# A change to a kernel

A Trainium2 kernel in raw Bass for eight cores. Each change is traced through the code before it is run; then its result is given, and at the end why.

## The inputs

From the reference program:

~~~python
kernel_name = 'mk_sandwich_d1_jaxref_2048_9138f5'
~~~

The reference program's inputs, by name, type and shape, before any split over the cores:

~~~text
L0_attn_hidden_states: float32 [4, 2048, 2048]
L0_attn_wq_a: float32 [2048, 64]
L0_attn_q_a_norm_w: float32 [64]
L0_attn_wq_b: float32 [64, 2048]
L0_attn_wkv_a: float32 [2048, 128]
L0_attn_kv_a_norm_w: float32 [64]
L0_attn_wkv_b: float32 [64, 2048]
L0_attn_wo: float32 [1024, 2048]
L0_ffn_W: float32 [2048, 2048]
L0_ffn_b: float32 [2048]
L0_ffn_lora_A: float32 [8, 16, 2048]
L0_ffn_lora_B: float32 [8, 2048, 16]
L0_ffn_gate_w: float32 [8, 2048]
L0_ffn_gate_b: float32 [8]
~~~

## The kernel

This version passes the check below. Parts that the changes do not touch are left out, as marked.

~~~python
import contextlib
import math
import numpy as np
import concourse.bass as bass
import concourse.mybir as mybir
from concourse.bass_utils import run_bass_kernel_spmd
F32 = mybir.dt.float32
BF16 = mybir.dt.bfloat16
AF = mybir.ActivationFunctionType
ALU = mybir.AluOpType
AX = mybir.AxisListType
D = 2048
SEQ = 2048
NB = 4
NH = 16
# ... lines 16 to 21 stand in the diff
ACT_PRJ = [9 * (rt + 1) if rt < RT_O else 9 * RT_O + 5 * (rt - RT_O + 1) for rt in range(RT_F)]
def _yarn_cos_sin(seq_len=SEQ, dim=64):
    ROPE_BASE, FACTOR = 10000.0, 40.0
    BETA_FAST, BETA_SLOW = 32.0, 1.0
    ORIG_MAX, MSCALE = 4096, 0.707
    def mscale(scale, m=1.0):
        if scale <= 1:
            return 1.0
        return 0.1 * m * math.log(scale) + 1.0
    exponents = np.arange(0, dim, 2, dtype=np.float64) / dim
# ... lines 32 to 39 left out
    ramp = np.clip((np.arange(dim // 2, dtype=np.float64) - low) / (high - low), 0.0, 1.0)
    inv_freq = freq_inter * ramp + freq_extra * (1.0 - ramp)
    t = np.arange(seq_len, dtype=np.float64)
    freqs = np.outer(t, inv_freq)
    msc = mscale(FACTOR, MSCALE) / mscale(FACTOR, 0.0)
    emb = np.concatenate([freqs, freqs], axis=-1)
    cos = (np.cos(emb) * msc).astype(np.float32).T
    sin = (np.sin(emb) * msc).astype(np.float32).T
# ... lines 48 to 50 left out
_PERM = np.arange(64).reshape(32, 2).T.reshape(64).copy()
_PERM_ROT = _PERM[(np.arange(64) + 32) % 64].copy()
class Ev:
    def __init__(self, st, nc, name):
        self.sem = st.enter_context(nc.semaphore(name))
        self.n = 0
    def after(self, inst):
        inst.then_inc(self.sem, 1)
        self.n += 1
        return self.n
def build_full():
    nc = bass.Bass("TRN2", target_bir_lowering=False)
    def din(name, shape):
# ... lines 64 to 73 stand in the diff
    agw_d = din("agw", [D, 136])
    bcat_d = din("bcat", [128, D])
    brow_d = din("brow", [1, D])
    gateb_d = din("gateb", [128, 8])
    cosk_d = din("cosk", [64, SEQ])
# ... lines 79 to 85 stand in the diff
        E = ST.enter_context
        def sem(name):
            return E(nc.semaphore(name))
        def sb(st, name, shape, dt=BF16):
# ... lines 90 to 96 stand in the diff
        kvnw_b = sb(ST, "kvnw_b", [64, 1], F32)
        eps_b = sb(ST, "eps_b", [128, 1], F32)
        eps_r = sb(ST, "eps_r", [128, 1], F32)
        st6b = [sb(ST, f"st6b{i}", [128, 24], F32) for i in range(2)]
        mvb = [sb(ST, f"mvb{i}", [128, 2], F32) for i in range(2)]
        rstdb = [sb(ST, f"rstdb{i}", [128, 1], F32) for i in range(2)]
        Wt_sb = [sb(ST, f"Wt{t}", [128, D]) for t in range(8)]
        wo_b = sb(ST, "wo_b", [128, 8 * D])
        woL = [sb(ST, f"woL{p}", [128, NQ]) for p in range(8)]
        ST12 = contextlib.ExitStack()
        cT = sb(ST12, "cT", [128, SEQ])
        rqT = sb(ST12, "rqT", [64, NQ])
# ... lines 109 to 115 stand in the diff
        wkvbv_b = sb(ST1, "wkvbv_b", [64, NH * 64])
        xtmp = [sb(ST1, f"xtmp{i}", [128, D], F32) for i in range(3)]
        lnb = [sb(ST1, f"lnb{i}", [128, D]) for i in range(2)]
        slab = [sb(ST1, f"slab{i}", [128, D]) for i in range(2)]
        prj = [sb(ST1, f"prj{i}", [128, 192]) for i in range(2)]
        sqs = [sb(ST1, f"sqs{i}", [128, 64], F32) for i in range(2)]
# ... lines 122 to 125 left out
        kpF = sb(ST1, "kpF", [64, SEQ])
        krx = sb(ST1, "krx", [64, SEQ])
        psP = ST1.enter_context(nc.psum_tensor("psP", [128, 1024], F32))
        psC = ST1.enter_context(nc.psum_tensor("psC", [128, 512], F32))
        psQ = ST1.enter_context(nc.psum_tensor("psQ", [128, 512], F32))
        psV = [ST1.enter_context(nc.psum_tensor(f"psV{i}", [128, 1024], F32)) for i in range(2)]
# ... lines 132 to 148 stand in the diff
        lnT2 = [sb(ST, f"lnT2_{q}", [128, D]) for q in range(RT_O)]
        xaT = sb(ST, "xaT", [128, RT_O * 128])
        agw_b = sb(ST, "agw_b", [128, RT_F * 136])
        st6c = [sb(ST, f"st6c{i}", [128, 24], F32) for i in range(2)]
        mvc = [sb(ST, f"mvc{i}", [128, 2], F32) for i in range(2)]
        rstdc = [sb(ST, f"rstdc{i}", [128, 1], F32) for i in range(2)]
# ... lines 155 to 174 left out
        psW = [STw.enter_context(nc.psum_tensor(f"psW{i}", [128, 2048], F32)) for i in range(2)]
        STw.close()
        STt = contextlib.ExitStack()
        psT2 = [STt.enter_context(nc.psum_tensor(f"psT2{i}", [128, 1024], F32)) for i in range(2)]
        psA2 = [STt.enter_context(nc.psum_tensor(f"psA2_{i}", [128, 512], F32)) for i in range(2)]
        psXT = STt.enter_context(nc.psum_tensor("psXT", [128, 512], F32))
# ... lines 181 to 187 stand in the diff
        d_wt = [sem(f"d_wt{t}") for t in range(RT_F)]
        d_xre = [sem(f"d_xre{i}") for i in range(2)]
        d_xmid = [sem(f"d_xmid{i}") for i in range(2)]
        d_xr2 = [sem(f"d_xr2{i}") for i in range(2)]
        d_out = [sem(f"d_out{i}") for i in range(2)]
        p_eps, p_V1 = sem("p_eps"), sem("p_V1")
        v_wq, v_stat, v_nb, v_slab = sem("v_wq"), sem("v_stat"), sem("v_nb"), sem("v_slab")
# ... lines 195 to 204 stand in the diff
        v_e2, a_e2, v_xaw, t_XT, v_xaT = sem("v_e2"), sem("a_e2"), sem("v_xaw"), sem("t_XT"), sem("v_xaT")
        t_F, v_mvf, a_rf, v_out = sem("t_F"), sem("v_mvf"), sem("a_rf"), sem("v_out")
        vs = Ev(ST, nc, "v_self")
        as_ = Ev(ST, nc, "a_self")
        blk = E(nc.Block())
        @blk.sync
        def _sync(sp):
            for dst, src in ((qnw_b, qnw_d), (kvnw_b, kvnw_d), (gateb_b, gateb_d)):
                sp.dma_start(out=dst[:, :], in_=src[:, :]).then_inc(d_small, 16)
            for rt in range(RT_F):
                if rt >= 3:
# ... lines 216 to 222 stand in the diff
                    sp.wait_ge(a_ln2, q - 1)
                sp.dma_start(out=xre[q % 2][:, :],
                             in_=x_full[q * 128:(q + 1) * 128, :]).then_inc(d_xre[q % 2], 16)
            for q in range(RT_O):
                sp.wait_ge(d_xmid[q % 2], 16 * (q // 2 + 1))
                if q < 2:
                    sp.wait_ge(d_xmid[q % 2], 16 * (RT_O // 2))
                    sp.wait_ge(a_ln2, RT_O)
                else:
                    sp.wait_ge(d_out[q % 2], 16 * (q // 2))
                sp.dma_start(out=xre[q % 2][:, :],
                             in_=xmid_d[q * 128:(q + 1) * 128, :]).then_inc(d_xr2[q % 2], 16)
        @blk.gpsimd
# ... lines 236 to 249 stand in the diff
            for rt in range(RT_F):
                pl.memset(Vsb[rt][:, :], 1.0).then_inc(p_V1, 1)
            pl.wait_ge(v_rope, 1)
            pl.dma_start(out=wo_b[:, :].rearrange("p (t c) -> p t c", c=D),
                         in_=wo_d.rearrange("(t p) c -> p t c", p=128)).then_inc(d_wo, 16)
# ... lines 255 to 261 stand in the diff
            pl.dma_start(out=agw_b[:, :].rearrange("p (t c) -> p t c", c=136),
                         in_=agw_d.rearrange("(t p) c -> p t c", p=128)).then_inc(d_agw, 16)
            for q in range(RT_O):
                pl.wait_ge(v_res, q + 1)
                pl.dma_start(out=xmid_d[q * 128:(q + 1) * 128, :],
                             in_=xre[q % 2][:, :]).then_inc(d_xmid[q % 2], 16)
            pl.wait_ge(t_T2, 4 * RT_O)
            pl.dma_start(out=bcat_b[:, :], in_=bcat_d[:, :]).then_inc(d_bcat, 16)
            for q in range(RT_O):
                pl.wait_ge(v_out, q + 1)
                pl.dma_start(out=out_d[q * 128:(q + 1) * 128, :],
                             in_=xre[q % 2][:, :]).then_inc(d_out[q % 2], 16)
            pl.wait_ge(d_out[0], 16 * (RT_O // 2))
            pl.wait_ge(d_out[1], 16 * (RT_O // 2))
        @blk.tensor
        def _tensor(te):
            def transposes(rt):
                i2 = rt % 2
                te.wait_ge(a_ln, rt + 1)
                for bi in range(4):
                    half = bi % 2
                    if half == 0 and 2 * rt + bi // 2 >= 1:
                        te.wait_ge(a_slab, 2 * rt + bi // 2)
                    if half == 1 and 2 * rt + bi // 2 >= 1:
                        te.wait_ge(v_slab, 2 * rt + bi // 2)
                    for t in range(4):
                        tt = bi * 4 + t
                        mm = te.matmul(psP[:, half * 512 + t * 128:half * 512 + (t + 1) * 128],
                                       lnb[i2][:, tt * 128:(tt + 1) * 128], ident_b[:, :],
                                       start=True, stop=True)
                    mm.then_inc(t_T, 1)
            def project(rt):
# ... lines 294 to 296 left out
                for g in range(4):
# ... lines 298 to 301 left out
                    for t in range(g * 4, (g + 1) * 4):
                        mm = te.matmul(psC[:, 0:192], slab[i2][:, t * 128:(t + 1) * 128],
                                       wqkva_b[:, t * 192:(t + 1) * 192], start=(t == 0),
                                       stop=(t == RT_F - 1), skip_group_check=True)
                mm.then_inc(t_C, 1)
            def flip(rt):
# ... lines 308 to 311 left out
                mm = te.matmul(psQ[:, 0:128], prj[i2][:, 0:128], ident_b[:, :], start=True, stop=True)
                if rt < RT_O:
                    mm = te.matmul(psQ[0:64, 128:256], prj[i2][:, 128:192], ident_b[:, :],
                                   start=True, stop=True)
                mm.then_inc(t_P, 1)
            def values(rt):
                pv = psV[rt % 2]
                te.wait_ge(v_ct, rt + 1)
                if rt >= 2:
                    te.wait_ge(a_V, rt - 1)
                te.matmul(pv[:, 0:512], cT[0:64, rt * 128:(rt + 1) * 128], wkvbv_b[:, 0:512],
# ... lines 323 to 331 stand in the diff
                    project(rt - 1)
                if rt >= 2:
# ... lines 334 to 339 stand in the diff
            flip(RT_F - 2)
            values(RT_F - 3)
# ... lines 342 to 429 stand in the diff
                    te.wait_ge(v_res, q - 1)
                for p in range(8):
                    for c in range(4):
                        mm = te.matmul(psW[q % 2][:, c * 512:(c + 1) * 512],
                                       woL[p][:, q * 128:(q + 1) * 128],
                                       wo_b[:, p * D + c * 512:p * D + (c + 1) * 512],
                                       start=(p == 0), stop=(p == 7), skip_group_check=True)
                mm.then_inc(t_W, 1)
            def flip2(q, bi):
# ... lines 439 to 444 left out
                for t in range(4):
                    tt = bi * 4 + t
                    half = bi // 2
                    mm = te.matmul(psT2[bi % 2][:, half * 512 + t * 128:half * 512 + (t + 1) * 128],
                                   ln2b[q][:, tt * 128:(tt + 1) * 128], ident_b[:, :],
                                   start=True, stop=True)
                mm.then_inc(t_T2, 1)
            def gate(q):
                if q >= 2:
                    te.wait_ge(v_xaw, q - 1)
                for g in range(4):
# ... lines 456 to 459 left out
                    for t in range(g * 4, (g + 1) * 4):
                        mm = te.matmul(psA2[q % 2][:, 0:136], lnT2[q][:, t * 128:(t + 1) * 128],
                                       agw_b[:, t * 136:(t + 1) * 136], start=(t == 0),
                                       stop=(t == RT_F - 1), skip_group_check=True)
                mm.then_inc(t_A, 1)
            def flip_xa(q):
# ... lines 466 to 468 left out
                te.matmul(psXT[:, 0:128], xaw[q % 2][:, :], ident_b[:, :], start=True,
# ... lines 470 to 489 left out
            for q in range(RT_O):
                if q >= 2:
                    te.wait_ge(v_out, q - 1)
                for t in range(RT_F):
                    if q == 0:
                        te.wait_ge(d_wt[t], 16)
                    for c in range(4):
                        te.matmul(psF[q % 2][:, c * 512:(c + 1) * 512],
                                  lnT2[q][:, t * 128:(t + 1) * 128],
                                  Wt_sb[t][:, c * 512:(c + 1) * 512], start=(t == 0), stop=False,
                                  skip_group_check=True)
                if q == 0:
                    te.wait_ge(d_bcat, 16)
                for c in range(4):
                    te.matmul(psF[q % 2][:, c * 512:(c + 1) * 512], xaT[:, q * 128:(q + 1) * 128],
                              bcat_b[:, c * 512:(c + 1) * 512], start=False, stop=False,
                              skip_group_check=True)
                for c in range(4):
                    mm = te.matmul(psF[q % 2][:, c * 512:(c + 1) * 512], ones_b[0:1, :],
                                   brow_b[0:1, c * 512:(c + 1) * 512], start=False, stop=True,
                                   skip_group_check=True)
                mm.then_inc(t_F, 1)
        @blk.scalar
        def _scalar(ac):
            def ln_apply(rt):
# ... lines 515 to 519 left out
                ac.activation(rstd[i2][:, :], rstd[i2][:, :], AF.Exp,
                              scale=-0.5).then_inc(a_rstd, 1)
# ... lines 522 to 524 left out
                ac.activation(lnb[i2][:, :], xtmp[rt % 3][:, :], AF.Identity,
                              bias=nbias[i2][:, 0:1], scale=rstd[i2][:, 0:1]).then_inc(a_ln, 1)
            def slab_out(rt, bi):
# ... lines 528 to 531 left out
                ac.activation(slab[i2][:, bi * 512:(bi + 1) * 512],
                              psP[:, 0:512], AF.Identity).then_inc(a_slab, 1)
            def rms(dst, col, src, i2):
                n = as_.after(ac.activation(sqs[i2][:, :], src, AF.Square,
                                            accum_out=rstd[col][:, 0:1]))
                ac.wait_ge(as_.sem, n)
                n = as_.after(ac.activation(rstd[col][:, :], rstd[col][:, :], AF.Ln,
                                            scale=1.0 / 64.0, bias=eps_r[:, 0:1]))
                ac.wait_ge(as_.sem, n)
                n = as_.after(ac.activation(rstd[col][:, :], rstd[col][:, :], AF.Exp, scale=-0.5))
                ac.wait_ge(as_.sem, n)
                return as_.after(ac.activation(dst, src, AF.Identity, scale=rstd[col][:, 0:1]))
            def norms(rt):
# ... lines 545 to 549 left out
                n = as_.after(ac.activation(prj[i2][:, 64:128], psC[:, 64:128], AF.Identity))
# ... lines 551 to 553 left out
            def values_out(rt):
                ac.wait_ge(t_V, rt + 1)
                ac.activation(Vsb[rt][:, :].rearrange("p (h c) -> p h c", c=65)[:, :, 0:64],
                              psV[rt % 2][:, 0:1024].rearrange("p (h c) -> p h c", c=64),
                              AF.Identity).then_inc(a_V, 1)
# ... lines 559 to 566 left out
                    norms(rt - 1)
                if rt == 3:
                    ac.wait_ge(p_V1, RT_F)
                if rt >= 3:
                    values_out(rt - 3)
            norms(RT_F - 1)
# ... lines 573 to 591 stand in the diff
                n = as_.after(ac.activation(rstdb[qb][:, :], mvb[qb][:, 1:2], AF.Ln,
                                            bias=eps_b[:, 0:1]))
                ac.wait_ge(as_.sem, n)
                ac.activation(rstdb[qb][:, :], rstdb[qb][:, :], AF.Exp, scale=-0.5).then_inc(a_rb, 1)
                ac.wait_ge(v_mvc, q + 1)
                n = as_.after(ac.activation(rstdc[qb][:, :], mvc[qb][:, 1:2], AF.Ln,
                                            bias=eps_b[:, 0:1]))
                ac.wait_ge(as_.sem, n)
                ac.activation(rstdc[qb][:, :], rstdc[qb][:, :], AF.Exp, scale=-0.5).then_inc(a_rc, 1)
                ac.wait_ge(v_nbc, q + 1)
                ac.activation(ln2b[q][:, :], xre[qb][:, :], AF.Identity, bias=nbc[qb][:, 0:1],
                              scale=rstdc[qb][:, 0:1]).then_inc(a_ln2, 1)
            def flip2_out(q, bi):
                ac.wait_ge(t_T2, 4 * q + bi + 1)
                half = bi // 2
                ac.activation(lnT2[q][:, bi * 512:(bi + 1) * 512],
                              psT2[0][:, half * 512:(half + 1) * 512], AF.Identity).then_inc(a_ev, 1)
            def gate_exp(q):
                ac.wait_ge(v_e2, q + 1)
                ac.activation(e2s[:, :], e2s[:, :], AF.Exp).then_inc(a_e2, 1)
# ... lines 612 to 617 left out
            for q in range(RT_O):
                qb = q % 2
                ac.wait_ge(v_mvf, q + 1)
                n = as_.after(ac.activation(rstdb[qb][:, :], mvb[qb][:, 1:2], AF.Ln,
                                            bias=eps_b[:, 0:1]))
                ac.wait_ge(as_.sem, n)
                ac.activation(rstdb[qb][:, :], rstdb[qb][:, :], AF.Exp, scale=-0.5).then_inc(a_rf, 1)
        @blk.vector
# ... lines 626 to 632 stand in the diff
                ve.wait_ge(d_x[rt % 3], 16 * (rt // 3 + 1))
                for i in range(4):
                    n = vs.after(ve.bn_stats(st6[i2][:, i * 6:(i + 1) * 6],
                                             xtmp[rt % 3][:, i * 512:(i + 1) * 512]))
                ve.wait_ge(vs.sem, n)
                if rt >= 2:
                    ve.wait_ge(a_lnrs, rt - 1)
                ve.bn_aggr(mv[i2][:, :], st6[i2][:, :]).then_inc(v_stat, 1)
            def ln_bias(rt):
# ... lines 642 to 645 left out
                ve.scalar_tensor_tensor(nbias[i2][:, :], mv[i2][:, 0:1], -1.0, rstd[i2][:, :],
                                        ALU.mult, ALU.mult).then_inc(v_nb, 1)
# ... lines 648 to 654 left out
            def latents(rt):
                ve.wait_ge(t_P, rt + 1)
                cols = slice(rt * 128, (rt + 1) * 128)
                if rt < RT_O:
                    ve.tensor_copy(rqT[:, cols], psQ[0:64, 128:256])
                ve.tensor_copy(kpF[:, cols], psQ[64:128, 0:128])
                ve.tensor_scalar(cT[0:64, cols], psQ[0:64, 0:128], kvnw_b[:, 0:1], None,
                                 ALU.mult).then_inc(v_ct, 1)
            ln_stats(0)
            ln_bias(0)
# ... lines 665 to 670 stand in the diff
                    ln_bias(rt + 1)
                if rt >= 2:
                    latents(rt - 2)
            latents(RT_F - 2)
            latents(RT_F - 1)
            ve.wait_ge(v_ct, RT_F)
            ve.wait_ge(d_rope, 32)
            ve.tensor_copy(krx[0:32, :], kpF[32:64, :])
            n = vs.after(ve.tensor_copy(krx[32:64, :], kpF[0:32, :]))
            ve.wait_ge(vs.sem, n)
            ve.tensor_tensor(krx[:, :], krx[:, :], sink_b[:, :], ALU.mult)
            n = vs.after(ve.tensor_tensor(kpF[:, :], kpF[:, :], cosk_b[:, :], ALU.mult))
# ... lines 683 to 743 stand in the diff
                for i in range(4):
                    n = vs.after(ve.bn_stats(st6b[qb][:, i * 6:(i + 1) * 6],
                                             psW[qb][:, i * 512:(i + 1) * 512]))
                ve.wait_ge(vs.sem, n)
                ve.bn_aggr(mvb[qb][:, :], st6b[qb][:, :]).then_inc(v_mvb, 1)
                ve.wait_ge(v_mvb, q + 1)
                ve.wait_ge(a_rb, q + 1)
                n = vs.after(ve.tensor_scalar(psW[qb][:, :], psW[qb][:, :], mvb[qb][:, 0:1],
                                              rstdb[qb][:, 0:1], ALU.subtract, op1=ALU.mult))
                ve.wait_ge(vs.sem, n)
                ve.wait_ge(d_xre[qb], 16 * (q // 2 + 1))
                ve.tensor_tensor(xre[qb][:, :], xre[qb][:, :], psW[qb][:, :],
                                 ALU.add).then_inc(v_res, 1)
                ve.wait_ge(v_res, q + 1)
                for i in range(4):
                    n = vs.after(ve.bn_stats(st6c[qb][:, i * 6:(i + 1) * 6],
# ... lines 760 to 763 left out
                ve.scalar_tensor_tensor(nbc[qb][:, :], mvc[qb][:, 0:1], -1.0, rstdc[qb][:, :],
                                        ALU.mult, ALU.mult).then_inc(v_nbc, 1)
            def flip2_out(q, bi):
                ve.wait_ge(t_T2, 4 * q + bi + 1)
                half = bi // 2
                ve.tensor_copy(lnT2[q][:, bi * 512:(bi + 1) * 512],
                               psT2[1][:, half * 512:(half + 1) * 512]).then_inc(v_ev, 1)
            def gate_a(q):
                ve.wait_ge(t_A, q + 1)
                n = vs.after(ve.tensor_tensor(lg[:, :], psA2[q % 2][:, 128:136], gateb_b[:, :],
                                              ALU.add))
                ve.wait_ge(vs.sem, n)
            def gate_m1(q):
                n = vs.after(ve.reduce_max(m1[:, :], lg[:, :], axis=AX.X))
                ve.wait_ge(vs.sem, n)
            def gate_l2(q):
                n = vs.after(ve.tensor_scalar(msk1[:, :], lg[:, :], m1[:, 0:1], None, ALU.is_ge))
                ve.wait_ge(vs.sem, n)
                n = vs.after(ve.scalar_tensor_tensor(l2t[:, :], msk1[:, :], -1e9, lg[:, :], ALU.mult,
                                                     ALU.add))
                ve.wait_ge(vs.sem, n)
            def gate_w(q):
                n = vs.after(ve.reduce_max(m2[:, :], l2t[:, :], axis=AX.X))
# ... lines 787 to 790 left out
                n = vs.after(ve.tensor_scalar(g1[:, :], e2s[:, :], 1.0, None, ALU.add))
                ve.wait_ge(vs.sem, n)
                n = vs.after(ve.reciprocal(g1[:, :], g1[:, :]))
                ve.wait_ge(vs.sem, n)
                ve.tensor_tensor(g2[:, :], e2s[:, :], g1[:, :], ALU.mult)
                n = vs.after(ve.tensor_scalar(w8[:, :], msk1[:, :], g1[:, 0:1], None, ALU.mult))
                ve.wait_ge(vs.sem, n)
                n = vs.after(ve.scalar_tensor_tensor(w8[:, :], msk2[:, :], g2[:, 0:1], w8[:, :],
                                                     ALU.mult, ALU.add))
                ve.wait_ge(vs.sem, n)
                n = vs.after(ve.tensor_copy(w128[:, :].rearrange("p (a b) -> p a b", a=8),
                                            bass.AP(w8, 0, [[8, 128], [1, 8], [0, 16]])))
# ... lines 803 to 805 left out
                ve.tensor_tensor(xaw[q % 2][:, :], psA2[q % 2][:, 0:128], w128[:, :],
                                 ALU.mult).then_inc(v_xaw, 1)
# ... lines 808 to 829 left out
            for q in range(RT_O):
                qb = q % 2
                ve.wait_ge(t_F, q + 1)
                for i in range(4):
                    n = vs.after(ve.bn_stats(st6b[qb][:, i * 6:(i + 1) * 6],
# ... lines 835 to 839 left out
                n = vs.after(ve.tensor_scalar(psF[qb][:, :], psF[qb][:, :], mvb[qb][:, 0:1],
                                              rstdb[qb][:, 0:1], ALU.subtract, op1=ALU.mult))
                ve.wait_ge(vs.sem, n)
                ve.wait_ge(d_xr2[qb], 16 * (q // 2 + 1))
                ve.tensor_tensor(xre[qb][:, :], xre[qb][:, :], psF[qb][:, :],
                                 ALU.add).then_inc(v_out, 1)
    return nc
def make_in_maps(ins):
    hs = np.ascontiguousarray(np.asarray(ins["L0_attn_hidden_states"], dtype=np.float32))
    wq_a = np.asarray(ins["L0_attn_wq_a"], dtype=np.float32)
    qnw = np.asarray(ins["L0_attn_q_a_norm_w"], dtype=np.float32)
    wq_b = np.asarray(ins["L0_attn_wq_b"], dtype=np.float32)
    wkv_a = np.asarray(ins["L0_attn_wkv_a"], dtype=np.float32)
    kvnw = np.asarray(ins["L0_attn_kv_a_norm_w"], dtype=np.float32)
    wkv_b = np.asarray(ins["L0_attn_wkv_b"], dtype=np.float32)
    wo = np.asarray(ins["L0_attn_wo"], dtype=np.float32)
    W = np.asarray(ins["L0_ffn_W"], dtype=np.float32)
    bffn = np.asarray(ins["L0_ffn_b"], dtype=np.float32)
    lora_A = np.asarray(ins["L0_ffn_lora_A"], dtype=np.float32)
    lora_B = np.asarray(ins["L0_ffn_lora_B"], dtype=np.float32)
    gate_w = np.asarray(ins["L0_ffn_gate_w"], dtype=np.float32)
# ... lines 861 to 877 stand in the diff
    agw = np.concatenate([lora_A.transpose(2, 0, 1).reshape(D, 128), gate_w.T],
                         axis=1)
    bcat = np.ascontiguousarray(lora_B.transpose(0, 2, 1).reshape(128, D))
    wt = np.ascontiguousarray(W.T)
    shared = dict(
# ... lines 883 to 894 stand in the diff
        b, half = c // 2, c % 2
        order = np.arange(SEQ) if half == 0 else np.r_[NQ:SEQ, 0:NQ]
        m = dict(shared)
        m["x_full"] = np.ascontiguousarray(hs[b][order])
        m["cosk"] = np.ascontiguousarray(cosk[:, order])
# ... lines 900 to 902 left out
def kernel(**ins):
# ... lines 904 to 906 left out
    out = np.empty((NB, SEQ, D), np.float32)
    for c in range(8):
        b, half = c // 2, c % 2
        out[b, half * NQ:(half + 1) * NQ, :] = np.asarray(res.results[c]["out"])
    return out
~~~

## The check

Each version is built for the chip and then run in the instruction-level simulator with its race detector on. The run must end, and the outputs must be finite and agree with the reference within bounds. A version can fail by a data race, a semaphore race, a deadlock, NaN or inf, wrong values, a read of memory that it has not written, or a refusal by the build. The simulator fills memory that was never written with NaN and refuses most reads of bytes that still belong to an earlier tile.

## Change 1, to the kernel above

~~~diff
--- before.py
+++ after.py
@@ -16,6 +16,8 @@
 RT_F = 16
 RT_O = 8
 NQ = 1024
+NE = 6
+LAG = 3
 SCALE = 128.0 ** -0.5
 EPS_LN = 1e-5
 EPS_RMS = 1e-6
@@ -64,10 +66,11 @@
         return nc.dram_tensor(name, shape, F32, kind="ExternalInput").ap()
     x_full = din("x_full", [SEQ, D])
     wqkva_d = din("wqkva", [D, 192])
-    wqbaug_d = din("wqbaug", [64, NH * 192])
+    wqbaug_d = din("wqbaug", [64, NH * 128])
     qnw_d = din("qnw", [64, 1])
     kvnw_d = din("kvnw", [64, 1])
-    ktwt_d = din("ktwt", [128, NH * 128])
+    wqnt_d = din("wqnt", [64, NH * 64])
+    wknt_d = din("wknt", [64, NH * 64])
     wkvbv_d = din("wkvbv", [64, NH * 64])
     wo_d = din("wo", [NH * 64, D])
     wt_d = din("wt", [D, D])
@@ -79,7 +82,6 @@
     sink_d = din("sink", [64, SEQ])
     ident_d = din("ident", [128, 128])
     ones_d = din("ones1", [1, 128])
-    sel_d = din("sel8", [8, 512])
     out_d = nc.dram_tensor("out", [NQ, D], F32, kind="ExternalOutput").ap()
     xmid_d = nc.dram_tensor("xmid", [NQ, D], F32, kind="Internal").ap()
     with contextlib.ExitStack() as ST:
@@ -90,7 +92,7 @@
             return st.enter_context(nc.sbuf_tensor(name, shape, dt))
         ident_b = sb(ST, "ident_b", [128, 128])
         ones_b = sb(ST, "ones_b", [1, 128])
-        sel_b = sb(ST, "sel_b", [8, 512])
+        ones_f = sb(ST, "ones_f", [65, 1], F32)
         brow_b = sb(ST, "brow_b", [1, D])
         gateb_b = sb(ST, "gateb_b", [128, 8], F32)
         qnw_b = sb(ST, "qnw_b", [64, 1], F32)
@@ -109,7 +111,8 @@
         Vsb = [sb(ST12, f"V{rt}", [128, 1040]) for rt in range(RT_F)]
         cosk_b = sb(ST12, "cosk_b", [64, SEQ])
         sink_b = sb(ST12, "sink_b", [64, SEQ])
-        ktwt_b = sb(ST12, "ktwt_b", [128, NH * 128])
+        wqnt_b = sb(ST12, "wqnt_b", [64, NH * 64])
+        wknt_b = sb(ST12, "wknt_b", [64, NH * 64])
         wqbaug_b = sb(ST12, "wqbaug_b", [64, NH * 192])
         ST1 = contextlib.ExitStack()
         wqkva_b = sb(ST1, "wqkva_b", [128, RT_F * 192])
@@ -132,17 +135,14 @@
         ST1.close()
         ST2 = contextlib.ExitStack()
         QX = [sb(ST2, f"QX{i}", [128, NQ]) for i in range(2)]
-        QT = [sb(ST2, f"QT{i}", [128, NQ]) for i in range(2)]
-        eS = [sb(ST2, f"eS{i}", [128, NQ]) for i in range(5)]
-        den_r = sb(ST2, "den_r", [1, NQ])
+        eS = [sb(ST2, f"eS{i}", [128, NQ]) for i in range(NE)]
+        O_s = sb(ST2, "O_s", [65, NQ], F32)
         recT_b = sb(ST2, "recT_b", [128, 8])
-        rec8_b = sb(ST2, "rec8_b", [8, 128])
-        recB = sb(ST2, "recB", [64, NQ])
         u_s = sb(ST2, "u_s", [64, 512], F32)
         t_s = sb(ST2, "t_s", [64, 512], F32)
         psS = [ST2.enter_context(nc.psum_tensor(f"psS{i}", [128, 1024], F32)) for i in range(2)]
-        psO = ST2.enter_context(nc.psum_tensor("psO", [128, 1024], F32))
-        psPr = ST2.enter_context(nc.psum_tensor("psPr", [128, 1024], F32))
+        psO = [ST2.enter_context(nc.psum_tensor(f"psO{i}", [128, 512], F32)) for i in range(3)]
+        psPr = ST2.enter_context(nc.psum_tensor("psPr", [128, 512], F32))
         ST2.close()
         ST12.close()
         xre = [sb(ST, f"xre{i}", [128, D], F32) for i in range(2)]
@@ -181,7 +181,7 @@
         STt.close()
         psF = [ST.enter_context(nc.psum_tensor(f"psF{i}", [128, 2048], F32)) for i in range(2)]
         d_small, d_rope, d_wq = sem("d_small"), sem("d_rope"), sem("d_wq")
-        d_ktwt, d_wkvbv, d_ident = sem("d_ktwt"), sem("d_wkvbv"), sem("d_ident")
+        d_wqk, d_wkvbv, d_ident = sem("d_wqk"), sem("d_wkvbv"), sem("d_ident")
         d_rows, d_wqkva = sem("d_rows"), sem("d_wqkva")
         d_x = [sem(f"d_x{i}") for i in range(3)]
         d_wo, d_agw, d_bcat = sem("d_wo"), sem("d_agw"), sem("d_bcat")
@@ -195,10 +195,10 @@
         a_lnrs, a_rstd, a_ln, a_slab = sem("a_lnrs"), sem("a_rstd"), sem("a_ln"), sem("a_slab")
         t_T, t_C, t_P, t_V = sem("t_T"), sem("t_C"), sem("t_P"), sem("t_V")
         v_ct, a_V, v_rope = sem("v_ct"), sem("a_V"), sem("v_rope")
-        t_S, t_O, t_Q, t_QX = sem("t_S"), sem("t_O"), sem("t_Q"), sem("t_QX")
-        t_den, t_r8, t_BC = sem("t_den"), sem("t_r8"), sem("t_BC")
-        a_exp, a_den = sem("a_exp"), sem("a_den")
-        v_qt, v_qx, v_rec, v_rec8, v_wol = sem("v_qt"), sem("v_qx"), sem("v_rec"), sem("v_rec8"), sem("v_wol")
+        t_wqk, v_wqk, p_one = sem("t_wqk"), sem("v_wqk"), sem("p_one")
+        t_S, t_O, t_Qa, t_Qb = sem("t_S"), sem("t_O"), sem("t_Qa"), sem("t_Qb")
+        t_den, t_BC, a_exp = sem("t_den"), sem("t_BC"), sem("a_exp")
+        v_qa, v_qx, v_oev, v_rec, v_wol = sem("v_qa"), sem("v_qx"), sem("v_oev"), sem("v_rec"), sem("v_wol")
         t_W, v_mvb, a_rb, v_res, v_mvc, a_rc = sem("t_W"), sem("v_mvb"), sem("a_rb"), sem("v_res"), sem("v_mvc"), sem("a_rc")
         v_nbc, a_ln2 = sem("v_nbc"), sem("a_ln2")
         t_T2, a_ev, v_ev, t_A = sem("t_T2"), sem("a_ev"), sem("v_ev"), sem("t_A")
@@ -216,7 +216,7 @@
                     sp.wait_ge(a_ln, rt - 2)
                 sp.dma_start(out=xtmp[rt % 3][:, :],
                              in_=x_full[rt * 128:(rt + 1) * 128, :]).then_inc(d_x[rt % 3], 16)
-            sp.wait_ge(v_wol, NH)
+            sp.wait_ge(v_wol, 2 * NH)
             for q in range(RT_O):
                 if q >= 2:
                     sp.wait_ge(d_xmid[q % 2], 16 * (q // 2))
@@ -236,14 +236,16 @@
         def _pool(pl):
             pl.dma_start(out=cosk_b[:, :], in_=cosk_d[:, :]).then_inc(d_rope, 16)
             pl.dma_start(out=sink_b[:, :], in_=sink_d[:, :]).then_inc(d_rope, 16)
-            pl.dma_start(out=wqbaug_b[:, :], in_=wqbaug_d[:, :]).then_inc(d_wq, 16)
-            pl.dma_start(out=ktwt_b[:, :], in_=ktwt_d[:, :]).then_inc(d_ktwt, 16)
+            pl.dma_start(out=wqbaug_b[:, :].rearrange("p (h c) -> p h c", c=192)[:, :, 64:192],
+                         in_=wqbaug_d.rearrange("p (h c) -> p h c", c=128)).then_inc(d_wq, 16)
+            pl.dma_start(out=wqnt_b[:, :], in_=wqnt_d[:, :]).then_inc(d_wqk, 16)
+            pl.dma_start(out=wknt_b[:, :], in_=wknt_d[:, :]).then_inc(d_wqk, 16)
             pl.dma_start(out=wkvbv_b[:, :], in_=wkvbv_d[:, :]).then_inc(d_wkvbv, 16)
             pl.memset(eps_b[:, :], EPS_LN).then_inc(p_eps, 1)
             pl.memset(eps_r[:, :], EPS_RMS).then_inc(p_eps, 1)
+            pl.memset(ones_f[:, :], 1.0).then_inc(p_one, 1)
             pl.dma_start(out=ident_b[:, :], in_=ident_d[:, :]).then_inc(d_ident, 16)
             pl.dma_start(out=ones_b[:, :], in_=ones_d[:, :]).then_inc(d_rows, 16)
-            pl.dma_start(out=sel_b[:, :], in_=sel_d[:, :]).then_inc(d_rows, 16)
             pl.dma_start(out=brow_b[:, :], in_=brow_d[:, :]).then_inc(d_rows, 16)
             pl.dma_start(out=wqkva_b[:, :].rearrange("p (t c) -> p t c", c=192),
                          in_=wqkva_d.rearrange("(t p) c -> p t c", p=128)).then_inc(d_wqkva, 16)
@@ -255,7 +257,7 @@
             for t in range(8):
                 pl.dma_start(out=Wt_sb[t][:, :],
                              in_=wt_d[t * 128:(t + 1) * 128, :]).then_inc(d_wt[t], 16)
-            pl.wait_ge(v_wol, NH)
+            pl.wait_ge(v_wol, 2 * NH)
             for t in range(8, RT_F):
                 pl.dma_start(out=Wt_sb[t][:, :],
                              in_=wt_d[t * 128:(t + 1) * 128, :]).then_inc(d_wt[t], 16)
@@ -323,9 +325,17 @@
                           start=True, stop=True)
                 te.matmul(pv[:, 512:1024], cT[0:64, rt * 128:(rt + 1) * 128], wkvbv_b[:, 512:1024],
                           start=True, stop=True).then_inc(t_V, 1)
+            def merge_qk():
+                te.wait_ge(d_wqk, 32)
+                for h in range(NH):
+                    mm = te.matmul(psV[0][0:64, h * 64:(h + 1) * 64], wqnt_b[:, h * 64:(h + 1) * 64],
+                                   wknt_b[:, h * 64:(h + 1) * 64], start=True, stop=True)
+                mm.then_inc(t_wqk, 1)
             te.wait_ge(d_ident, 16)
             for rt in range(RT_F):
                 transposes(rt)
+                if rt == 0:
+                    merge_qk()
                 if rt == 1:
                     te.wait_ge(d_wqkva, 16)
                 if rt >= 1:
@@ -334,6 +344,7 @@
                     flip(rt - 2)
                 if rt == 3:
                     te.wait_ge(d_wkvbv, 16)
+                    te.wait_ge(v_wqk, 1)
                 if rt >= 3:
                     values(rt - 3)
             project(RT_F - 1)
@@ -342,88 +353,101 @@
             flip(RT_F - 1)
             values(RT_F - 2)
             values(RT_F - 1)
-            def head_q(h, c):
+            def query_a(h, c):
+                mm = te.matmul(psPr[:, :], wqbaug_b[:, h * 192:h * 192 + 128],
+                               rqT[:, c * 512:(c + 1) * 512], start=True, stop=True)
                 if c == 1:
-                    te.wait_ge(v_qt, 2 * h + 1)
-                elif h >= 2:
-                    te.wait_ge(v_wol, h - 1)
-                te.matmul(psPr[:, 0:512], wqbaug_b[:, h * 192:h * 192 + 128],
-                          rqT[:, c * 512:(c + 1) * 512], start=True, stop=True)
-                te.matmul(psPr[0:64, 512:1024], wqbaug_b[:, h * 192 + 128:h * 192 + 192],
-                          rqT[:, c * 512:(c + 1) * 512], start=True, stop=True).then_inc(t_Q, 1)
-            def head_qx(h):
-                te.wait_ge(v_qt, 2 * h + 2)
-                for c in range(2):
-                    te.matmul(psPr[:, c * 512:(c + 1) * 512], ktwt_b[:, h * 128:(h + 1) * 128],
-                              QT[h % 2][:, c * 512:(c + 1) * 512], start=True,
-                              stop=True).then_inc(t_QX, 1)
+                    mm._wait_ge(v_qx, 2 * h + 1)
+                elif h == 1:
+                    mm._wait_ge(v_qx, 2)
+                elif h >= 3:
+                    mm._wait_ge(v_wol, 2 * (h - 2))
+                elif h == 2:
+                    mm._wait_ge(v_qx, 4)
+                mm.then_inc(t_Qa, 1)
+            def query_b(h, c):
+                te.matmul(psPr[0:64, :], wqbaug_b[:, h * 192 + 128:h * 192 + 192],
+                          rqT[:, c * 512:(c + 1) * 512], start=True,
+                          stop=True).then_inc(t_Qb, 1)._wait_ge(v_qa, 2 * h + c + 1)
             def den_flip(h):
-                te.wait_ge(a_den, h + 1)
-                te.wait_ge(v_qx, 2 * min(h + 2, NH))
+                te.wait_ge(v_oev, 2 * h + 2)
+                if h + 2 < NH:
+                    te.wait_ge(v_qx, 2 * (h + 2) + 2)
+                else:
+                    te.wait_ge(v_wol, 2 * h)
                 for c in range(8):
-                    mm = te.matmul(psPr[:, c:c + 1], den_r[0:1, c * 128:(c + 1) * 128],
-                                   ones_b[0:1, 0:1], start=True, stop=True)
+                    mm = te.matmul(psPr[:, c:c + 1], O_s[64:65, c * 128:(c + 1) * 128],
+                                   ones_f[64:65, 0:1], start=True, stop=True)
                 mm.then_inc(t_den, 1)
-            def rec_flip(h):
-                te.wait_ge(v_rec, h + 1)
-                te.matmul(psPr[0:8, 128:256], recT_b[:, :], ident_b[:, :], start=True,
-                          stop=True).then_inc(t_r8, 1)
-            def rec_spread(h):
-                te.wait_ge(v_rec8, h + 1)
-                for c in range(8):
-                    mm = te.matmul(psPr[0:64, c * 128:(c + 1) * 128], sel_b[0:8, c * 64:(c + 1) * 64],
-                                   rec8_b[0:8, 0:128], start=True, stop=True)
+            def rec_spread(h, half):
+                if half == 0:
+                    te.wait_ge(v_rec, h + 1)
+                else:
+                    te.wait_ge(v_wol, 2 * h + 1)
+                for c in range(4):
+                    mm = te.matmul(psPr[0:64, c * 128:(c + 1) * 128],
+                                   bass.AP(recT_b, 4 * half + c, [[8, 128], [0, 64]]),
+                                   ident_b[:, :], start=True, stop=True)
                 mm.then_inc(t_BC, 1)
-            def scores(h, kt):
-                g = h * RT_F + kt
+            def scores(g):
+                h, kt = divmod(g, RT_F)
                 if kt == 0:
                     te.wait_ge(v_qx, 2 * h + 2)
-                mm = te.matmul(psS[g % 2][:, 0:512], cT[:, kt * 128:(kt + 1) * 128],
-                               QX[h % 2][:, 0:512], start=True, stop=True)
-                if g >= 2:
-                    mm._wait_ge(a_exp, g - 1)
-                te.matmul(psS[g % 2][:, 512:1024], cT[:, kt * 128:(kt + 1) * 128],
-                          QX[h % 2][:, 512:1024], start=True, stop=True).then_inc(t_S, 1)
-            def attend(h, kt):
-                if kt == 0 and h >= 1:
-                    te.wait_ge(v_wol, h)
-                te.matmul(psO[0:65, 0:512], Vsb[kt][:, h * 65:(h + 1) * 65], eS[kt % 5][:, 0:512],
-                          start=(kt == 0), stop=(kt == RT_F - 1),
-                          skip_group_check=True)._wait_ge(a_exp, h * RT_F + kt + 1)
-                te.matmul(psO[0:65, 512:1024], Vsb[kt][:, h * 65:(h + 1) * 65],
-                          eS[kt % 5][:, 512:1024], start=(kt == 0), stop=(kt == RT_F - 1),
-                          skip_group_check=True).then_inc(t_O, 1)
+                for c in range(2):
+                    mm = te.matmul(psS[g % 2][:, c * 512:(c + 1) * 512],
+                                   cT[:, kt * 128:(kt + 1) * 128],
+                                   QX[h % 2][:, c * 512:(c + 1) * 512], start=True, stop=True)
+                    if c == 0 and g >= 2:
+                        mm._wait_ge(a_exp, g - 1)
+                mm.then_inc(t_S, 1)
+            def attend(g):
+                h, kt = divmod(g, RT_F)
+                for c in range(2):
+                    i = 2 * h + c
+                    mm = te.matmul(psO[i % 3][0:65, :], Vsb[kt][:, h * 65:(h + 1) * 65],
+                                   eS[g % NE][:, c * 512:(c + 1) * 512], start=(kt == 0),
+                                   stop=(kt == RT_F - 1), skip_group_check=True)
+                    if kt == 0 and i >= 3:
+                        mm._wait_ge(v_oev, i - 2)
+                    if kt == RT_F - 1:
+                        mm.then_inc(t_O, 1)
             te.wait_ge(v_wq, 1)
-            te.wait_ge(d_ktwt, 16)
-            te.wait_ge(d_rows, 48)
+            te.wait_ge(p_one, 1)
+            te.wait_ge(d_rows, 32)
             te.wait_ge(v_rope, 1)
             te.wait_ge(a_V, RT_F)
-            head_q(0, 0)
-            head_q(0, 1)
-            head_qx(0)
-            for h in range(NH):
-                for kt in range(RT_F):
-                    scores(h, kt)
-                    if h > 0 and kt == 0:
+            query_a(0, 0)
+            query_b(0, 0)
+            query_a(0, 1)
+            query_b(0, 1)
+            for g in range(NH * RT_F):
+                h, kt = divmod(g, RT_F)
+                scores(g)
+                if g >= LAG:
+                    attend(g - LAG)
+                if h + 1 < NH:
+                    if kt == 0:
+                        query_a(h + 1, 0)
+                    if kt == 2:
+                        query_b(h + 1, 0)
+                    if kt == 5:
+                        query_a(h + 1, 1)
+                    if kt == 7:
+                        query_b(h + 1, 1)
+                if h > 0:
+                    if kt == 9:
                         den_flip(h - 1)
-                    if h > 0 and kt == 1:
-                        rec_flip(h - 1)
-                    if h > 0 and kt == 2:
-                        rec_spread(h - 1)
-                    if kt >= 4:
-                        attend(h, kt - 4)
-                    if h + 1 < NH and kt == 6:
-                        head_q(h + 1, 0)
-                    if h + 1 < NH and kt == 9:
-                        head_q(h + 1, 1)
-                    if h + 1 < NH and kt == 12:
-                        head_qx(h + 1)
-                for kt in range(RT_F - 4, RT_F):
-                    attend(h, kt)
+                    if kt == 10:
+                        rec_spread(h - 1, 0)
+                    if kt == 12:
+                        rec_spread(h - 1, 1)
+            te.wait_ge(a_exp, NH * RT_F)
+            for g in range(NH * RT_F - LAG, NH * RT_F):
+                attend(g)
             den_flip(NH - 1)
-            rec_flip(NH - 1)
-            rec_spread(NH - 1)
-            te.wait_ge(v_wol, NH)
+            rec_spread(NH - 1, 0)
+            rec_spread(NH - 1, 1)
+            te.wait_ge(v_wol, 2 * NH)
             te.wait_ge(d_wo, 16)
             for q in range(RT_O):
                 if q >= 2:
@@ -573,19 +597,9 @@
             values_out(RT_F - 3)
             values_out(RT_F - 2)
             values_out(RT_F - 1)
-            for h in range(NH):
-                for kt in range(RT_F):
-                    g = h * RT_F + kt
-                    if kt >= 5:
-                        ac.wait_ge(t_O, g - 4)
-                    elif h >= 1:
-                        ac.wait_ge(t_O, (h - 1) * RT_F + (15 if kt == 0 else 10 + kt) + 1)
-                    ac.activation(eS[kt % 5][:, :], psS[g % 2][:, 0:1024], AF.Exp,
-                                  scale=SCALE).then_inc(a_exp, 1)._wait_ge(t_S, g + 1)
-                ac.wait_ge(t_O, (h + 1) * RT_F)
-                if h >= 1:
-                    ac.wait_ge(t_den, h)
-                ac.activation(den_r[0:1, :], psO[64:65, 0:1024], AF.Identity).then_inc(a_den, 1)
+            for g in range(NH * RT_F):
+                ac.activation(eS[g % NE][:, :], psS[g % 2][:, :], AF.Exp,
+                              scale=SCALE).then_inc(a_exp, 1)._wait_ge(t_S, g + 1)
             for q in range(RT_O):
                 qb = q % 2
                 ac.wait_ge(v_mvb, q + 1)
@@ -626,7 +640,8 @@
         def _vector(ve):
             ve.wait_ge(d_wq, 16)
             ve.wait_ge(d_small, 48)
-            ve.tensor_scalar(wqbaug_b[:, :], wqbaug_b[:, :], qnw_b[:, 0:1], None,
+            wq3 = wqbaug_b[:, :].rearrange("p (h c) -> p h c", c=192)
+            ve.tensor_scalar(wq3[:, :, 64:192], wq3[:, :, 64:192], qnw_b[:, 0:1], None,
                              ALU.mult).then_inc(v_wq, 1)
             def ln_stats(rt):
                 i2 = rt % 2
@@ -665,6 +680,11 @@
             for rt in range(RT_F):
                 if rt + 1 < RT_F:
                     ln_stats(rt + 1)
+                if rt == 2:
+                    ve.wait_ge(t_wqk, 1)
+                    ve.tensor_scalar(wq3[:, :, 0:64],
+                                     psV[0][0:64, :].rearrange("p (h c) -> p h c", c=64),
+                                     qnw_b[:, 0:1], None, ALU.mult).then_inc(v_wqk, 1)
                 slab_out(rt, 1)
                 slab_out(rt, 3)
                 if rt + 1 < RT_F:
@@ -683,61 +703,62 @@
             ve.wait_ge(vs.sem, n)
             ve.wait_ge(t_V, RT_F)
             ve.tensor_tensor(cT[64:128, :], kpF[:, :], krx[:, :], ALU.add).then_inc(v_rope, 1)
-            def q_rope(h, c):
-                hb = h % 2
+            def query_a(h, c):
                 cols = slice(c * 512, (c + 1) * 512)
-                ve.wait_ge(t_Q, 2 * h + c + 1)
-                if h >= 2:
-                    ve.wait_ge(t_QX, 2 * (h - 1))
-                ve.tensor_copy(QT[hb][0:64, cols], psPr[0:64, 0:512])
-                ve.tensor_tensor(u_s[:, :], psPr[64:128, 0:512], cosk_b[:, cols], ALU.mult)
-                n = vs.after(ve.tensor_tensor(t_s[:, :], psPr[0:64, 512:1024], sink_b[:, cols],
-                                              ALU.mult))
-                ve.wait_ge(vs.sem, n)
-                ve.tensor_tensor(QT[hb][64:128, cols], u_s[:, :], t_s[:, :],
-                                 ALU.add).then_inc(v_qt, 1)
-            def qx_out(h):
-                if h >= 2:
+                ve.wait_ge(t_Qa, 2 * h + c + 1)
+                if h >= 2 and c == 0:
                     ve.wait_ge(t_S, (h - 1) * RT_F)
-                for c in range(2):
-                    cols = slice(c * 512, (c + 1) * 512)
-                    ve.wait_ge(t_QX, 2 * h + c + 1)
-                    ve.tensor_copy(QX[h % 2][:, cols], psPr[:, cols]).then_inc(v_qx, 1)
-            def rec_t(h):
+                ve.tensor_copy(QX[h % 2][0:64, cols], psPr[0:64, :])
+                ve.tensor_tensor(u_s[:, :], psPr[64:128, :], cosk_b[:, cols],
+                                 ALU.mult).then_inc(v_qa, 1)
+            def query_b(h, c):
+                cols = slice(c * 512, (c + 1) * 512)
+                ve.wait_ge(t_Qb, 2 * h + c + 1)
+                n = vs.after(ve.tensor_tensor(t_s[:, :], psPr[0:64, :], sink_b[:, cols], ALU.mult))
+                ve.wait_ge(vs.sem, n)
+                ve.tensor_tensor(QX[h % 2][64:128, cols], u_s[:, :], t_s[:, :],
+                                 ALU.add).then_inc(v_qx, 1)
+            def heads_evict(h, c):
+                i = 2 * h + c
+                ve.wait_ge(t_O, i + 1)
+                if h >= 1:
+                    ve.wait_ge(v_wol, 2 * (h - 1) + c + 1)
+                ve.tensor_copy(O_s[:, c * 512:(c + 1) * 512],
+                               psO[i % 3][0:65, :]).then_inc(v_oev, 1)
+            def inverse(h):
                 ve.wait_ge(t_den, h + 1)
-                if h >= 1:
-                    ve.wait_ge(t_r8, h)
                 with nc.allow_low_precision(reason="1/denom stored bf16 for the broadcast matmul"):
                     ve.reciprocal(recT_b[:, :], psPr[:, 0:8]).then_inc(v_rec, 1)
-            def rec_8(h):
-                ve.wait_ge(t_r8, h + 1)
-                if h >= 1:
-                    ve.wait_ge(t_BC, h)
-                ve.tensor_copy(rec8_b[:, :], psPr[0:8, 128:256]).then_inc(v_rec8, 1)
-            def heads_out(h):
+            def heads_out(h, c):
                 p, ph = h // 2, h % 2
-                ve.wait_ge(t_BC, h + 1)
-                n = vs.after(ve.tensor_copy(recB[:, :], psPr[0:64, 0:1024]))
-                ve.wait_ge(vs.sem, n)
-                ve.wait_ge(t_O, (h + 1) * RT_F)
-                ve.wait_ge(a_den, h + 1)
-                ve.tensor_tensor(woL[p][ph * 64:(ph + 1) * 64, :], psO[0:64, 0:1024], recB[:, :],
-                                 ALU.mult).then_inc(v_wol, 1)
-            q_rope(0, 0)
-            q_rope(0, 1)
-            qx_out(0)
+                cols = slice(c * 512, (c + 1) * 512)
+                ve.wait_ge(v_oev, 2 * h + 2)
+                ve.wait_ge(t_BC, 2 * h + c + 1)
+                ve.tensor_tensor(woL[p][ph * 64:(ph + 1) * 64, cols], O_s[0:64, cols],
+                                 psPr[0:64, :], ALU.mult).then_inc(v_wol, 1)
+            query_a(0, 0)
+            query_b(0, 0)
+            query_a(0, 1)
+            query_b(0, 1)
             for h in range(NH):
+                if h + 1 < NH:
+                    query_a(h + 1, 0)
                 if h > 0:
-                    rec_t(h - 1)
-                    rec_8(h - 1)
-                    heads_out(h - 1)
+                    heads_evict(h - 1, 0)
+                    heads_evict(h - 1, 1)
                 if h + 1 < NH:
-                    q_rope(h + 1, 0)
-                    q_rope(h + 1, 1)
-                    qx_out(h + 1)
-            rec_t(NH - 1)
-            rec_8(NH - 1)
-            heads_out(NH - 1)
+                    query_b(h + 1, 0)
+                    query_a(h + 1, 1)
+                    query_b(h + 1, 1)
+                if h > 0:
+                    inverse(h - 1)
+                    heads_out(h - 1, 0)
+                    heads_out(h - 1, 1)
+            heads_evict(NH - 1, 0)
+            heads_evict(NH - 1, 1)
+            inverse(NH - 1)
+            heads_out(NH - 1, 0)
+            heads_out(NH - 1, 1)
             for q in range(RT_O):
                 qb = q % 2
                 ve.wait_ge(t_W, q + 1)
@@ -861,17 +882,15 @@
     gate_b = np.asarray(ins["L0_ffn_gate_b"], dtype=np.float32)
     cosk, sink = _yarn_cos_sin()
     wqkva = np.concatenate([wkv_a[:, 0:64], wkv_a[:, 64 + _PERM], wq_a], axis=1)
-    wqbaug = np.empty((64, NH * 192), np.float32)
+    wqbaug = np.empty((64, NH * 128), np.float32)
+    wqnt = np.empty((64, NH * 64), np.float32)
+    wknt = np.empty((64, NH * 64), np.float32)
     for h in range(NH):
         base = h * 128
-        wqbaug[:, h * 192:h * 192 + 64] = wq_b[:, base:base + 64]
-        wqbaug[:, h * 192 + 64:h * 192 + 128] = wq_b[:, base + 64 + _PERM]
-        wqbaug[:, h * 192 + 128:h * 192 + 192] = wq_b[:, base + 64 + _PERM_ROT]
-    ktwt = np.zeros((128, NH * 128), np.float32)
-    eye64 = np.eye(64, dtype=np.float32)
-    for h in range(NH):
-        ktwt[0:64, h * 128:h * 128 + 64] = wkv_b[:, h * 128:h * 128 + 64].T
-        ktwt[64:128, h * 128 + 64:h * 128 + 128] = eye64
+        wqbaug[:, base:base + 64] = wq_b[:, base + 64 + _PERM]
+        wqbaug[:, base + 64:base + 128] = wq_b[:, base + 64 + _PERM_ROT]
+        wqnt[:, h * 64:(h + 1) * 64] = wq_b[:, base:base + 64].T
+        wknt[:, h * 64:(h + 1) * 64] = wkv_b[:, base:base + 64].T
     wkvbv = np.empty((64, NH * 64), np.float32)
     for h in range(NH):
         wkvbv[:, h * 64:(h + 1) * 64] = wkv_b[:, h * 128 + 64:h * 128 + 128]
@@ -883,12 +902,11 @@
         wqkva=wqkva, wqbaug=wqbaug,
         qnw=np.ascontiguousarray(qnw.reshape(64, 1)),
         kvnw=np.ascontiguousarray(kvnw.reshape(64, 1)),
-        ktwt=ktwt, wkvbv=wkvbv, wo=wo, wt=wt, agw=agw, bcat=bcat,
+        wqnt=wqnt, wknt=wknt, wkvbv=wkvbv, wo=wo, wt=wt, agw=agw, bcat=bcat,
         brow=bffn.reshape(1, D),
         gateb=np.broadcast_to(gate_b.reshape(1, 8), (128, 8)),
         ident=np.eye(128, dtype=np.float32),
-        ones1=np.ones((1, 128), np.float32),
-        sel8=np.repeat(np.eye(8, dtype=np.float32), 64, axis=1))
+        ones1=np.ones((1, 128), np.float32))
     shared = {k: np.ascontiguousarray(v, dtype=np.float32) for k, v in shared.items()}
     in_maps = []
     for c in range(8):
~~~

### Trace

1. Hunks in the diff's order.
- Constants `NE = 6`, `LAG = 3`.
- DRAM inputs: `wqbaug_d` is narrowed to 128 columns per head, `wqnt_d`/`wknt_d` replace `ktwt_d`, `sel_d` goes.
- SBUF: `ones_f` fp32 [65,1] replaces `sel_b`; `wqnt_b`/`wknt_b` replace `ktwt_b`; ST2 drops `QT`, `den_r`, `rec8_b`, `recB` and gains one `eS` and fp32 `O_s`.
- PSUM: `psO` is three one-bank tensors, `psPr` one bank.
- Semaphores are renamed; `v_wol` now totals 32.
- Pool: strided `wqbaug` load, `ones_f` memset.
- PE: `merge_qk`, new query, den, spread, scores and attend order.
- ACT: only the exp loop, without `t_O` waits.
- DVE: the merged weight scale, queries, evictions, inverse, outputs.
- Host: merged weight inputs.

2. Space. ST12 swaps 4096 bytes for 2 x 2048. ST2 changes by -4096 + 2048 - 2048 + 4096 - 256 - 2048 = -2304 bytes. PSUM in ST2 is 2x2 + 3 + 1 = 8 banks. Everything fits.

3. Merged weights, values. `merge_qk` forms out[r,m] = sum over d of wq_b[r,d]·wkv_b[m,d], and DVE scales rows by `qnw_b`. The old path applied wq_b, then `ktwt` with wkv_b transposed and an identity for the rope rows. The new `query_a` yields rows 0:64 directly and rope rows 64:128; `query_b` uses columns 128:192. Host columns base:base+64 (`_PERM`) and +64 (`_PERM_ROT`) land at 64:128 and 128:192 of each 192 block through the [64,16,128] DMA. The algebra agrees.

4. Merged weights, order. Could `wqbaug_b[..., 0:64]` be read unwritten? DVE writes it at rt 2 after `t_wqk`; PE waits `v_wqk` at rt 3, before any `query_a`. Columns 64:192 are covered by `v_wq`. `psV[0]` is next written by `values(0)`, after the same `v_wqk` wait. Deadlock? PE raises `t_wqk` in rt 0, needing `d_wqk` 32 (two DMAs of 16) and, for `transposes(0)` ahead of it, `d_ident`, `a_ln` 1 and slab evictions that ACT and DVE do at rt 0. DVE's wait at rt 2 therefore clears. Each of the 16 matmuls is a start/stop of its own, so clearing of bits in the bank loses nothing.

5. `d_rows` is now raised by `ones_b` and `brow_b`: 32, matching the wait. `ones_f` is memset over 65 partitions and `p_one` is waited on.

6. `eS` write after read. ACT writes `eS[g % 6]` after only `t_S >= g+1`. Who proves `attend(g-6)` is finished? PE order is scores(g), attend(g-3), so attend(g-4) and earlier precede scores(g). The Trainium skill's TensorE page states matmuls start and complete in program order, so `t_S = g+1` implies attend(g-6) is complete. At g=6, attend(0), issued after scores(3), precedes scores(6). Closed with room to spare.

7. `eS` read after write. attend has lost its `a_exp` wait. attend(g-3) follows scores(g), whose first matmul waits `a_exp >= g-1`, meaning exps 0..g-2 are complete. First trip g=3: `a_exp >= 2`, exp 0 is there. Last three: `te.wait_ge(a_exp, NH * RT_F)`. The stationary operand is `Vsb`, long complete, so an LDWEIGHTS pulled ahead does no harm; `eS` is the moving operand.

8. `psS`: scores(g) overwrites slot g%2 after exp g-2, the same count `g-1`.

9. `psO` rotation. i=2h+c. `mm._wait_ge(v_oev, i - 2)` means evictions 0..i-3 are done, exactly the earlier user of bank i%3. Head 1: i=2 uses fresh bank 2; i=3 needs `v_oev >= 1`. Can this hang? attend(16) is issued at g=19. Eviction (0,0) needs `t_O >= 1`, raised by attend(15) at g=18. DVE reaches it after `query_a(2,0)`, whose `t_Qa` comes from g=16. PE's `query_b(2,0)` at g=18 needs `v_qa` 5, given by that `query_a`. No cycle. `t_O` rises once per chunk, in order, so `i + 1` matches.

10. `psPr`, one bank, chain of users for middle head h=5. kt 0: `query_a(6,0)` waits `v_wol >= 8`, i.e. heads_out(3,1), the last reader after rec_spread(3,1). kt 2: `query_b(6,0)` waits `v_qa >= 13`. kt 5: `query_a(6,1)` waits `v_qx >= 13`. kt 7: `v_qa >= 14`. kt 9: den_flip(4) waits `v_oev >= 10` and `v_qx >= 14`. kt 10: `v_rec >= 5`. kt 12: `v_wol >= 9`. Each but `v_oev >= 10`, which is for `O_s`, is the count of the prior reader. DVE's order in that iteration (query_a, two evictions, query_b, query_a, query_b, inverse, two outputs) meets PE's order with no cycle.

11. Edges of that chain. `query_a(1,0)` waits `v_qx` 2, `query_a(2,0)` waits 4: right, since no den work precedes them. Head 15: den_flip(14) takes the else branch, `v_wol >= 28`, head 13 out. Final den_flip(15): 30. The first `query_a(0,0)` follows `a_V >= 16` and `v_rope`, so earlier PSUM readers are finished.

12. `O_s`. Eviction of head h comes after inverse(h-1), which waited on `t_den`, so PE's read of row 64 is finished; heads_out(h-1,c) is covered by `v_wol >= 2*(h-1)+c+1`. den_flip waits for both halves, `2h+2`.

13. `QX` and scratch. `query_a(h,0)` waits `t_S >= (h-1)*16`, the last scores of head h-2. `u_s` is written before `t_s`, and the wait on `t_s` precedes the add; the VectorE queue is strict FIFO, and the wait removes the stale same-engine read. scores(h,0) waits `v_qx >= 2h+2`. `u_s` is rewritten for c=1 only after `t_Qa`, which followed `v_qx`.

14. Operand legality. den_flip: lhsT `O_s[64:65,128]` and rhs `ones_f[64:65,1]` are both fp32 and both start at partition 64, an allowed row tile; output column c is one fp32. rec_spread: stationary step 0, 64 columns, partition step 8, which is one row of `recT_b`; the result is recT[n,c] on 64 rows, the needed reciprocal. heads_out has one PSUM input only. The eviction copies 65 partitions from 0. The skill gives no rule against a zero column step: its column-step range includes it.

15. Reuse after the phase. `v_wol` 32 gates `xre`, the second half of `Wt_sb` and `psW`. The last heads_out needs `t_BC` 32, behind every PE matmul, and PE waited `a_exp` 256, so ACT is finished too. All printed `v_wol` users carry the new count. ST2 tiles over ST1 are first written after `v_rope`, `a_V` and the first `t_Qa` or `t_S`.

16. Weighing. No fault was found. The riskiest new access is ACT's overwrite of `eS[g % NE]` with no `t_O` wait, closed by `mm.then_inc(t_S, 1)` behind attend(g-4) on an in-order PE. The residual risk is a builder rule on the fp32 one-row matmul at partition 64 or the zero-step stationary operand. The forecast is that the version passes.

Verdict before the run: it passes the check (chance of passing: 87 in 100).

### Result

The version passed the check. It also gave the right result on a Trainium2 chip.

## Why change 1 passed

A near version failed with a data race:

~~~text
RaceCondition: Single-core race (core 0)
WRITE(O_s) without proper synchronization with prior op READ(O_s) which is DVE instruction #373, but this WRITE is only synchronized with DVE instructions through #372.
Prior Instruction I-5307 : DVE TensorTensor out=[dt.bfloat16@woL6_set+66048:[[1024, 64], [1, 512]]] in=[dt.float32@O_s_set+512:[[1024, 64], [1, 512]], dt.float32@psPr_set:[[512, 64], [1, 512]]] op=AluOpType.mult  update:S[v_wol]++1
Current Instruction I-5311 : DVE TensorCopy out=[dt.float32@O_s_set+512:[[1024, 65], [1, 512]]] in=[dt.float32@psO2_set:[[512, 65], [1, 512]]]  update:S[v_oev]++1
~~~

From that version to this one:

~~~diff
--- before.py
+++ after.py
@@ -722,4 +722,6 @@
                 i = 2 * h + c
                 ve.wait_ge(t_O, i + 1)
+                if h >= 1:
+                    ve.wait_ge(v_wol, 2 * (h - 1) + c + 1)
                 ve.tensor_copy(O_s[:, c * 512:(c + 1) * 512],
                                psO[i % 3][0:65, :]).then_inc(v_oev, 1)
~~~

The easiest place to break was `O_s`. DVE both reads it in `heads_out(h, c)` and rewrites it for the next head in `heads_evict(h, c)`. The lines that keep it right are `if h >= 1:` and `ve.wait_ge(v_wol, 2 * (h - 1) + c + 1)`, which hold the copy until the multiply that read the same half has raised `v_wol`.

The near version lacks exactly those two lines. Its message pairs I-5307, the TensorTensor that reads `O_s_set+512` and updates `v_wol`, with I-5311, the TensorCopy that writes `O_s_set+512` and updates `v_oev`; the write is synchronized only through DVE instruction #372, while the read is #373. The +512 column and `psO2_set` mark the c = 1 half: `woL6` means head 12 or 13, and i % 3 = 2 with i = 2h + 1 fits evicting head 14, so the reader is head 13. There the wait asks for `v_wol >= 28`, which is that multiply's own increment.

The rule, from the message: the detector does not take DVE queue order as completion; a wait or an explicit drain must cover the earlier read. `inverse(h - 1)` covers only PE's read of row 64 through `t_den`.

The trace in hindsight. The forecast was right. Step 12 decided it, naming `v_wol >= 2*(h-1)+c+1` as the cover for `heads_out`. Step 16 ranked `eS` as riskiest, a judgement the near run does not bear out but no false number.

Step 11's counts hold, and so does its closing sentence: PE waits `v_rope` and `a_V >= 16` before `query_a(0, 0)`. Step 2's sum is right: -4096 + 2048 - 2048 + 4096 - 256 - 2048 = -2304. 

Step 14 leaned on FWL's column-step range for the zero step, which is no legality rule; the pass settles that doubt and the fp32 matmul at partition 64 for the build, and the chip run gave the right result.

To carry over. When one DVE scratch tile is both read and later rewritten by DVE, check that a wait or an explicit drain before the rewrite covers the last reader, half by half, rather than trusting queue order.
